# A change to a kernel

A Trainium2 kernel in raw Bass. Each change is traced through the code before it is run; then its result is given, and at the end why.

## The inputs

From the reference program:

~~~python
kernel_name = 'mk_seq_postln_d4_jaxref_r8_c8ce41'
~~~

The reference program's inputs, by name, type and shape:

~~~text
L0_attn_x: float32 [4, 512, 128]
L0_attn_QK: float32 [128, 128]
L0_attn_VO: float32 [128, 128]
L0_ffn_w1_w: float32 [512, 128]
L0_ffn_w1_s: float32 [512]
L0_ffn_w2_w: float32 [512, 128]
L0_ffn_w2_s: float32 [512]
L0_ffn_h1_w: float32 [512, 512]
L0_ffn_h1_s: float32 [512]
L0_ffn_h2_w: float32 [512, 512]
L0_ffn_h2_s: float32 [512]
L0_ffn_w3_w: float32 [128, 512]
L0_ffn_w3_s: float32 [128]
L1_attn_Wq: float32 [1024, 128]
L1_attn_Wk: float32 [256, 128]
L1_attn_Wv: float32 [256, 128]
L1_attn_Wo: float32 [128, 1024]
L1_ffn_fast_b: float32 [16, 16]
L1_ffn_w_fc: float32 [512, 128]
L1_ffn_w_proj: float32 [128, 512]
L1_ffn_u: float32 [512, 16]
L1_ffn_v: float32 [16, 128]
L1_ffn_gate: float32 []
L2_attn_W_attn: float32 [3072, 128]
L2_attn_b_attn: float32 [3072]
L2_attn_W_proj: float32 [128, 1024]
L2_attn_b_proj: float32 [128]
L2_ffn_Wg: float32 [128, 8]
L2_ffn_bg: float32 [8]
L2_ffn_W1: float32 [8, 128, 512]
L2_ffn_W2: float32 [8, 512, 128]
L2_ffn_W3: float32 [8, 128, 512]
L3_attn_Wq: float32 [128, 1024]
L3_attn_bq: float32 [1024]
L3_attn_Wk: float32 [128, 1024]
L3_attn_bk: float32 [1024]
L3_attn_Wv: float32 [128, 1024]
L3_attn_bv: float32 [1024]
L3_attn_Wo: float32 [1024, 128]
L3_attn_bo: float32 [128]
L3_ffn_router_W: float32 [128, 8]
L3_ffn_router_b: float32 [8]
L3_ffn_W1: float32 [8, 128, 512]
L3_ffn_b1: float32 [8, 512]
L3_ffn_W2: float32 [8, 512, 128]
L3_ffn_b2: float32 [8, 128]
~~~

## The kernel

This version passes the check below. Parts that the changes do not touch are left out, as marked.

~~~python
from collections import namedtuple
from contextlib import ExitStack
import numpy as np
import concourse.bass as bass
from concourse import mybir
FP32 = mybir.dt.float32
ALU = mybir.AluOpType
ACT = mybir.ActivationFunctionType
AX = mybir.AxisListType
P = 128
BATCH, T = 4, 512
NT = T // P
HID = 512
NM = HID // P
HD = 64
NH = 16
NPAIR = NH // 2
NKV = 4
NE = 8
RANK = 16
EPS = 1e-5
NEG = -1.0e38
BIG = 3.0e38
# ... lines 24 to 28 left out
OWN = 8
# ... lines 30 to 33 left out
        at, out = 0, []
# ... lines 35 to 44 left out
def transformer(nc, inp, out, last_stage=8):
    ctx = ExitStack()
    with ctx:
        def sb(name, cols, rows=P):
            return ctx.enter_context(nc.sbuf_tensor(name, [rows, cols], FP32))
        sems = []
        def sem(name):
            s = ctx.enter_context(nc.semaphore(name))
            sems.append(s)
            return s
        ident = sb("ident", P)
        ustrict = sb("ustrict", P)
        ones = sb("ones", P)
        cmask = sb("cmask", T + P)
        prio = sb("prio", NE)
        mhalf = sb("mhalf", NT)
# ... lines 61 to 67 stand in the diff
        wo1 = sb("wo1", NPAIR * P)
        wfc = sb("wfc", HID)
        wpj = sb("wpj", NM * P)
# ... lines 71 to 78 stand in the diff
        wk3 = sb("wk3", NH * HD)
# ... lines 80 to 86 stand in the diff
        b2_3 = sb("b2_3", P)
        x = sb("x", T)
        xT = sb("xT", T)
# ... lines 90 to 99 stand in the diff
            a = arena[:, top[0]:top[0] + cols]
            top[0] += cols
            assert top[0] <= AR + LENT, top[0]
            return a
# ... lines 104 to 106 left out
        w3_0 = take(NM * P)
# ... lines 108 to 111 left out
        rinv = take(NH * NT)
        PRG = [take(2 * T) for _ in range(4)]
        PR = [PRG[j // 2][:, j % 2 * T:(j % 2 + 1) * T] for j in range(NT)]
        start = top[0]
# ... lines 116 to 123 stand in the diff
        KA = take(NPAIR * T)
        PT = [take(2 * T) for _ in range(2)]
# ... lines 126 to 131 left out
        HA = take(NM * T)
# ... lines 133 to 152 left out
        AT = [take(NH * HD) for _ in range(2)]
# ... lines 154 to 161 left out
        rows = take(16)
# ... lines 163 to 167 left out
        psum = ctx.enter_context(nc.psum_tensor("psum", [P, 8, 512], FP32))
        psS = [psum[:, 0, :], psum[:, 1, :]]
# ... lines 170 to 175 stand in the diff
        early, rect, late = score_chunks()
        chunks = early + rect + late
# ... lines 178 to 188 left out
        q_out = sem("q_out")
# ... lines 190 to 193 left out
        with nc.Block() as block:
# ... lines 195 to 208 left out
            def _(act):
                def load(dst, src):
                    act.dma_start(dst, src).then_inc(weights_in, 16)
                    n_w[0] += 16
                load(wqk0[:], inp["L0_attn_QK"])
                load(wvo0[:], inp["L0_attn_VO"])
                for dst, src in ffn0_weights:
# ... lines 216 to 222 stand in the diff
                         inp["L1_attn_Wk"].rearrange("d (k c) -> d k c", c=HD))
                load(wv1[:], inp["L1_attn_Wv"])
                load(tiles(wo1[:]), inp["L1_attn_Wo"].rearrange("(k p) n -> p k n", p=P))
# ... lines 226 to 232 stand in the diff
                load(wk3[:], inp["L3_attn_Wk"])
                load(wv3[:], inp["L3_attn_Wv"])
                load(tiles(wo3[:]), inp["L3_attn_Wo"].rearrange("(k p) n -> p k n", p=P))
# ... lines 236 to 242 stand in the diff
                load(b2_3[0:NE, :], inp["L3_ffn_b2"])
                act.wait_ge(weights_in, n_w[0])
            @block.gpsimd
            def _(pool):
# ... lines 247 to 265 left out
            def _(dve):
# ... lines 267 to 294 left out
                dve.wait_ge(q_pe, NM + 1)
# ... lines 296 to 302 stand in the diff
                for m in range(NM + 1):
# ... lines 304 to 313 left out
                pe.wait_ge(lr_sb, 1)
# ... lines 315 to 321 stand in the diff
        y_out = sem("y_out")
# ... lines 323 to 338 stand in the diff
        w_in = [sem(f"w_in{j}") for j in range(NSLOT)]
        w0_in = sem("w0_in")
        def arrived(j):
            return w_in[j % NSLOT], 16 * sum(3 if i < NE else 2 for i in range(j % NSLOT, j + 1, NSLOT))
        nrm = norm_sems("norm")
        a0, a1, a2 = attn_sems("a0"), heads_sems("a1"), heads_sems("a2")
        f0, f1 = ffn_sems("f0"), ffn_sems("f1")
# ... lines 346 to 399 stand in the diff
            nc.tensor.matmul(psN[:, 0:T], wqk0[:], xT[:], start=True, stop=True).then_inc(s["q"], 1)
            pe.wait_ge(s["q_sb"], 1)
# ... lines 402 to 404 left out
            for u in range(NT):
                pe.wait_ge(s["probs"], u + 1)
                if u >= 2:
                    pe.wait_ge(s["pt"], u - 1)
# ... lines 409 to 425 stand in the diff
            nc.scalar.activation(QT, psN[:, 0:T], ACT.Copy).then_inc(s["q_sb"], 1)
            for u in range(NT):
                act.wait_ge(s["negmax"], u + 1)
                nc.scalar.activation(PR[u], psum[:, (0, 1, 6, 7)[u], :], ACT.Exp, bias=nb[:, u:u + 1],
                                     scale=float(P) ** -0.5, accum_out=rsum[:, u:u + 1]).then_inc(s["probs"], 1)
            for u in range(NT):
# ... lines 432 to 439 stand in the diff
                dve.wait_ge(s["scores"], u + 1)
                nc.vector.tensor_reduce(mx[:, u:u + 1], psum[:, (0, 1, 6, 7)[u], :], AX.X, ALU.max).then_inc(s["masked"], 1)
                dve.wait_ge(s["masked"], u + 1)
                nc.vector.tensor_scalar(nb[:, u:u + 1], mx[:, u:u + 1], -float(P) ** -0.5, None, ALU.mult)\
# ... lines 444 to 457 stand in the diff
        GX = psum[:, 4:6, :]
        GO = [psum[:, 6, :], psum[:, 7, :]]
        LX, LO = 2, 3
        class Group:
            def __init__(self, i, p0, first_unit):
                self.i, self.p0, self.u0 = i, p0, first_unit
                self.n = (i + 1) * P
                self.pairs = T // self.n
                self.end = first_unit + 2 * self.pairs
                self.queries = slice(i * P, (i + 1) * P)
# ... lines 468 to 475 left out
            return out
# ... lines 477 to 496 stand in the diff
            for j, (kind, a) in enumerate(A.fills):
                if j >= 4:
                    pe.wait_ge(s["moved"], j - 3)
# ... lines 500 to 510 left out
                if A is A2 and j == 5:
# ... lines 512 to 517 stand in the diff
                    g = A.groups[t]
                    if t >= 2:
                        pe.wait_ge(s["masked"], A.groups[t - 2].end)
# ... lines 521 to 525 left out
                    last.then_inc(s["scores"], 1)
                if 0 <= t - LX < A.ng:
# ... lines 528 to 537 stand in the diff
            if b > 0:
                pe.wait_ge(s["pt"], b)
# ... lines 540 to 548 left out
            last.then_inc(s["xt"], 1)
        def heads_values(pe, A, b):
            s, g = A.s, A.groups[b]
# ... lines 552 to 567 stand in the diff
        def heads_act(act, A):
            s = A.s
            for j, (kind, a) in enumerate(A.fills):
                act.wait_ge(s["filled"], j + 1)
                n, bias = 512, 0.0
# ... lines 573 to 575 left out
                else:
                    dst = (QA if kind == "Q" else KA)[:, a * T:(a + 1) * T]
                    if A.bias is not None:
                        c = a + (NPAIR if kind == "K" else 0)
# ... lines 580 to 585 stand in the diff
                        for half in range(2):
                            pr, u = two(PRG[t % 4])[:, half, g.cols(j)], g.u0 + 2 * j + half
                            act.wait_ge(s["masked"], u + 1)
# ... lines 589 to 591 left out
                if 0 <= b < A.ng:
# ... lines 593 to 598 left out
                    else:
                        nc.scalar.activation(two(PT[b % 2])[:, :, 0:n], GX[:, :, 0:n], ACT.Copy).then_inc(s["pt"], 1)
                b = t - LO
# ... lines 602 to 609 stand in the diff
                if t < A.ng:
# ... lines 611 to 633 left out
                if A.half_on_dve() and 0 <= b < A.ng:
                    n = A.groups[b].n * A.groups[b].pairs
                    dve.wait_ge(s["xt"], b + 1)
                    if b >= 2:
                        dve.wait_ge(s["pv"], b - 1)
                    nc.vector.tensor_copy(PT[b % 2][:, T:T + n], GX[:, 1, 0:n]).then_inc(s["pt_dve"], 1)
                b = t - LO
# ... lines 641 to 648 stand in the diff
                g = A.groups[t]
                pool.wait_ge(s["rinv"], t + 1)
                for j in range(g.pairs):
                    for half in range(2):
# ... lines 653 to 658 stand in the diff
                nc.tensor.matmul(BS[i][:, 0:(i + 1) * P], QA[0:HD, i * P:(i + 1) * P], KA[0:HD, 0:(i + 1) * P],
# ... lines 660 to 694 left out
        def prune_round(dve, i, r):
            c = (i + 1) * P
            W, K = BM[:, i * T:i * T + c], KP[:, 0:c]
# ... lines 698 to 711 left out
        def ffn0_pe(pe):
# ... lines 713 to 719 left out
                    nc.tensor.matmul(up_bank(m, j), w[:, m * P:(m + 1) * P], xT[:], start=True, stop=True).then_inc(s["up"], 1)
            for layer, (w, h) in enumerate(zip(wh_0, (HA, HB))):
                for m in range(NM):
# ... lines 723 to 728 left out
                    done = NM + layer * NM + m
                    if layer * NM + m >= 2:
                        pe.wait_ge(s["act"], done - 1)
                    for k in range(NM):
# ... lines 733 to 743 stand in the diff
                act.wait_ge(s["up"], 2 * m + 1)
                if m >= 2:
                    act.wait_ge(s["hid"], m - 1)
# ... lines 747 to 762 left out
        def ffn1_pe(pe):
            s = f1
            x_ready(pe, 3)
            for m in range(NM):
# ... lines 767 to 777 stand in the diff
                act.wait_ge(s["up"], m + 1)
                if m >= 2:
                    act.wait_ge(s["hid"], m - 1)
# ... lines 781 to 785 left out
                nc.vector.tensor_tensor(HA[:, m * T:(m + 1) * T], TMP[m % 2], psS[m % 2], ALU.mult).then_inc(s["hid"], 1)
# ... lines 787 to 802 left out
        def moe_pe(pe, s, stage, wg, top2, base):
            x_ready(pe, stage)
# ... lines 805 to 810 stand in the diff
                    last = nc.tensor.transpose(psO[0:NE, i * P:(i + 1) * P], G[:, i * NE:(i + 1) * NE], ident[:])
                last.then_inc(s["gT"], 1)
            def spread(e):
# ... lines 814 to 853 left out
                nc.tensor.matmul(psO, b2_3[0:NE, :], GT[0:NE, :], start=False, stop=True).then_inc(s["downs"], 1)
# ... lines 855 to 933 left out
                    nc.vector.tensor_tensor(HR[n % 3], TMP[n % 2], up_bank(n, 1), ALU.mult).then_inc(s["hid"], 1)
# ... lines 935 to 937 left out
                    nc.vector.tensor_tensor(HR[n % 3], TMP[n % 2], XS[e % 2], ALU.mult).then_inc(s["hid"], 1)
# ... lines 939 to 942 left out
        scratch = psum[:, 2, :]
        HB_ = NH * HD // 2
        NC = len(chunks)
# ... lines 946 to 952 stand in the diff
        V0_AT = NC - 1
# ... lines 954 to 968 left out
        def queries_on(a, ch, piece):
            k, nk, w, at = piece
# ... lines 971 to 973 left out
        def fill_qk(pe, tt, j):
            if tt > 0:
# ... lines 976 to 982 stand in the diff
                    pe.wait_ge(c3["qk_sb"], 4 * tt + 3)
# ... lines 984 to 988 left out
        def fill_v(pe, tt, j):
            c = slice(j * 512, (j + 1) * 512)
            nc.tensor.matmul(psV[:, c], xT[:, tt * P:(tt + 1) * P], wv3[:, c], start=True, stop=False)
# ... lines 992 to 1001 stand in the diff
            first = n % NC in (0, EARLY)
            for k, nk, w, at in ch.pieces:
                for j in range(nk):
                    seen = w - j if ch.ragged else w
                    for f in range(0, seen, 8):
                        rows = NH * min(8, seen - f)
# ... lines 1008 to 1018 left out
        def channel_pe(pe):
            s = c3
            x_ready(pe, 6)
            for j in range(4):
# ... lines 1023 to 1028 stand in the diff
                    if tt > 0 and c == 0:
                        pe.wait_ge(s["attn"], 2 * tt - 1)
# ... lines 1031 to 1058 left out
                if c == V0_AT and tt + 1 < NT:
                    pe.wait_ge(s["w"], tt * NC + LATE)
# ... lines 1061 to 1066 stand in the diff
                dst = (K3, Q3)[j // 2][tt % 2]
                act.wait_ge(s["qk"], 4 * tt + j + 1)
# ... lines 1069 to 1091 left out
            for n in range(NALL):
# ... lines 1093 to 1096 left out
                if c == Q0_AT and tt + 1 < NT:
                    act.wait_ge(s["qk_sb"], 4 * tt + 8)
                    act.wait_ge(s["d"], (tt + 1) * NC)
                    nc.scalar.activation(psM[0], Q3[(tt + 1) % 2][:, 0:HB_], ACT.Copy).then_inc(s["q_ps"], 1)
                if tt + 1 < NT and c in MOVE_AT:
# ... lines 1102 to 1107 stand in the diff
                tt, c = n // NC, n % NC
# ... lines 1109 to 1114 stand in the diff
                q_half = Q3[tt % 2][:, ch.half * HB_:(ch.half + 1) * HB_]
                for piece in ch.pieces:
                    k, nk, w, at = piece
# ... lines 1118 to 1123 stand in the diff
            def then(ins):
                chain[0] += 1
# ... lines 1126 to 1173 left out
            def finish(tt, half):
# ... lines 1175 to 1182 left out
                if tt >= 2:
                    dve.wait_ge(s["proj"], tt - 1)
# ... lines 1185 to 1196 stand in the diff
            subtract(0)
            subtract(1)
            for n in range(NALL):
                tt, c = n // NC, n % NC
                if tt > 0:
                    if c == MAX_0:
# ... lines 1203 to 1210 stand in the diff
                    if c == SCAN:
                        scan_keys(tt + 1)
                    if c == MAX_1:
                        maxima(tt + 1, 1)
                if n + 2 < NALL:
# ... lines 1216 to 1222 stand in the diff
                @block.sync
                def _(sp):
                    xin = inp["L0_attn_x"][bass.ds(b, 1)].rearrange("o (i p) d -> p (o i) d", p=P)
# ... lines 1226 to 1232 stand in the diff
                    y = out[bass.ds(b, 1)].rearrange("o (i p) d -> p (o i) d", p=P)
                    sp.dma_start(y, tiles(x[:])).then_inc(y_out, 16)
# ... lines 1235 to 1237 left out
                def _(pe):
                    pe.wait_ge(x_in, 16)
                    for i in range(NT):
                        last = nc.tensor.transpose(psO[:, i * P:(i + 1) * P], x[:, i * P:(i + 1) * P], ident[:])
# ... lines 1242 to 1323 stand in the diff
    import concourse.bacc as bacc
# ... lines 1325 to 1346 left out
~~~

## The check

Each version is built for the chip and then run in the instruction-level simulator with its race detector on. The run must end, and the outputs must be finite and agree with the reference within bounds. A version can fail by a data race, a semaphore race, a deadlock, NaN or inf, wrong values, a read of memory that it has not written, or a refusal by the build. The simulator fills memory that was never written with NaN and refuses most reads of bytes that still belong to an earlier tile. The race detector takes semaphore waits and drains, with what follows from them, as order. Queue order serves between TensorE's matmuls and transposes, except in the row-tile case below; on another engine it does not order a compute instruction's write after an earlier compute instruction's read, whatever the distance. It also counts as data races, when nothing orders them, two engines on one PSUM bank and 32-partition quadrant, reads included; two matmuls from different row tiles of one tiling mode into one bank and quadrant; and two Pool instructions in which different Q7 cores both read or both write the same 16 partitions, the cores being counted from each operand's start partition. A wait on an engine's compute instruction covers its earlier compute instructions. Most reads of SBUF or PSUM bytes last written under another tensor's name are refused, padding included.

## Change 1, to the kernel above

~~~diff
--- before.py
+++ after.py
@@ -61,7 +61,8 @@
         first = [sb(f"first{j}", NH * HD) for j in range(2)]
         wqk0 = sb("wqk0", P)
         wvo0 = sb("wvo0", P)
-        s_0 = sb("s_0", 4 * NM + 1)
+        s_0 = sb("s_0", 4 * NM)
+        s3_0 = sb("s3_0", P)
         wq1 = sb("wq1", NH * HD)
         wk1 = sb("wk1", NKV * P)
         wv1 = sb("wv1", NKV * HD)
@@ -71,8 +72,6 @@
         wa2 = sb("wa2", 3 * NH * HD)
         wo2 = sb("wo2", NPAIR * P)
         ba2 = sb("ba2", 3 * NPAIR)
-        bp2 = sb("bp2", 1)
-        bo2 = sb("bo2", 1)
         wg2 = sb("wg2", NE)
         bg2 = sb("bg2", NE)
         wq3 = sb("wq3", NH * HD)
@@ -80,7 +79,7 @@
         wv3 = sb("wv3", NH * HD)
         wo3 = sb("wo3", NPAIR * P)
         bqkv3 = sb("bqkv3", NH * HD)
-        bo3 = sb("bo3", 1)
+        bo = sb("bo", P)
         wg3 = sb("wg3", NE)
         bg3 = sb("bg3", NE)
         b1_3 = sb("b1_3", NE * NM)
@@ -90,10 +89,9 @@
         rT = sb("rT", T)
         stats = sb("stats", 6 * NT)
         mv = sb("mv", 2 * NT)
-        veps = sb("veps", NT)
         rstd = sb("rstd", NT)
         stream = [sb(f"stream{j}", SLOT) for j in range(NSLOT)]
-        AR, LENT = 24576, 2 * HID + 2 * NM * HID + NM * P
+        AR, LENT = 24192, 2 * HID + 2 * NM * HID + NM * P
         arena = sb("arena", AR + LENT)
         top = [AR]
         def take(cols):
@@ -116,8 +114,6 @@
         OT = take(T)
         QT = take(T)
         PT0 = take(NT * T)
-        RB = take(T)
-        RS = take(T)
         top[0] = start
         V = take(NT * NH * HD)
         QA = take(NPAIR * T)
@@ -170,6 +166,7 @@
         psT = psum[:, 2, :]
         psO = psum[:, 3, :]
         psR = [psum[:, j, 0:P] for j in (2, 5, 6, 7)]
+        A0_ROWS = [psum[:, j, 0:P] for j in (0, 1, 6, 7)]
         psN = psum[:, 4:6, :].rearrange("p a n -> p (a n)")
         def tiles(a, n=P):
             return a.rearrange("p (a n) -> p a n", n=n)
@@ -216,7 +213,7 @@
                     load(dst, src)
                 for j, name in enumerate(("w1", "w2", "h1", "h2")):
                     load(s_0[:, j * NM:(j + 1) * NM], inp[f"L0_ffn_{name}_s"])
-                load(s_0[:, 4 * NM:4 * NM + 1], inp["L0_ffn_w3_s"])
+                load(s3_0[:], inp["L0_ffn_w3_s"].partition_broadcast(P))
                 load(wq1[:], inp["L1_attn_Wq"])
                 for half in range(2):
                     load(tiles(wk1[:])[:, :, half * HD:(half + 1) * HD],
@@ -226,7 +223,7 @@
                 load(wa2[:], inp["L2_attn_W_attn"])
                 load(tiles(wo2[:]), inp["L2_attn_W_proj"].rearrange("(k p) n -> p k n", p=P))
                 load(ba2[:], inp["L2_attn_b_attn"])
-                load(bp2[:], inp["L2_attn_b_proj"])
+                load(bo[0:1, :], inp["L2_attn_b_proj"].rearrange("(o n) -> o n", o=1))
                 load(wg2[:], inp["L2_ffn_Wg"])
                 load(bg2[:], inp["L2_ffn_bg"].partition_broadcast(P))
                 load(wq3[:], inp["L3_attn_Wq"])
@@ -236,7 +233,7 @@
                 load(bqkv3[0:1, :], inp["L3_attn_bq"].rearrange("(o n) -> o n", o=1))
                 load(bqkv3[32:33, :], inp["L3_attn_bk"].rearrange("(o n) -> o n", o=1))
                 load(bqkv3[64:65, :], inp["L3_attn_bv"].rearrange("(o n) -> o n", o=1))
-                load(bo3[:], inp["L3_attn_bo"])
+                load(bo[32:33, :], inp["L3_attn_bo"].rearrange("(o n) -> o n", o=1))
                 load(wg3[:], inp["L3_ffn_router_W"])
                 load(bg3[:], inp["L3_ffn_router_b"].partition_broadcast(P))
                 load(b1_3[:], inp["L3_ffn_b1"])
@@ -296,7 +293,7 @@
                 nc.vector.tensor_tensor(wfc[:], absw, psS[0], ALU.add).then_inc(q_out, 1)
                 nc.vector.tensor_copy(wpj[:], psO).then_inc(q_out, 1)
                 dve.wait_ge(fold_pe, 1)
-                nc.vector.tensor_tensor(bo2[:], bp2[:], psN[:, 0:1], ALU.add).then_inc(q_out, 1)
+                nc.vector.tensor_tensor(bo[0:1, :], bo[0:1, :], psN[0:1, 0:P], ALU.add).then_inc(q_out, 1)
             @block.tensor
             def _(pe):
                 pe.wait_ge(consts, 12 + NE)
@@ -315,7 +312,7 @@
                 nc.tensor.matmul(psS[1], T1[0:RANK, :], uT[0:RANK, :], start=True, stop=True).then_inc(lr_pe, 1)
                 pe.wait_ge(weights_in, n_w[0])
                 for p in range(NPAIR):
-                    last = nc.tensor.matmul(psN[:, 0:1], wo2[:, p * P:(p + 1) * P], ba2[:, 2 * NPAIR + p:2 * NPAIR + p + 1],
+                    last = nc.tensor.matmul(psN[0:1, 0:P], ba2[:, 2 * NPAIR + p:2 * NPAIR + p + 1], wo2[:, p * P:(p + 1) * P],
                                      start=p == 0, stop=p == NPAIR - 1)
                 last.then_inc(fold_pe, 1)
         x_in = sem("x_in")
@@ -323,16 +320,15 @@
         first_loop_sem = len(sems) - 2
         x0 = {k: sem(f"x0_{k}") for k in ("xps", "xT")}
         def norm_sems(name):
-            return {k: sem(f"{name}_{k}") for k in ("res", "resT", "stat", "aggr", "veps", "rstd", "x", "xps", "xT")}
+            return {k: sem(f"{name}_{k}") for k in ("sum", "sumT", "stat", "aggr", "rstd", "x", "xps", "xT")}
         def attn_sems(name):
             return {k: sem(f"{name}_{k}") for k in (
-                "q", "q_sb", "scores", "masked", "negmax", "probs", "xt", "pt", "pv", "rinv", "spread", "r", "r_sb", "OT",
-                "proj")}
+                "q", "q_sb", "scores", "masked", "negmax", "probs", "xt", "pt", "pv", "rinv", "OT", "proj", "rows")}
         def heads_sems(name):
             return {k: sem(f"{name}_{k}") for k in (
-                "filled", "moved", "scores", "masked", "negmax", "probs", "rinv", "scaled", "xt", "pt", "pt_dve", "pv", "OT", "proj")}
+                "filled", "moved", "scores", "masked", "probs", "rinv", "scaled", "xt", "pt", "pt_dve", "pv", "OT", "proj", "rows")}
         def ffn_sems(name):
-            return {k: sem(f"{name}_{k}") for k in ("up", "act", "hid", "down")}
+            return {k: sem(f"{name}_{k}") for k in ("w3", "up", "act", "hid", "down")}
         def moe_sems(name):
             return {k: sem(f"{name}_{k}") for k in (
                 "logits", "route", "exp", "gates", "gT", "gT_sb", "gb", "gb_sb", "up", "act", "hid", "downs")}
@@ -346,54 +342,69 @@
         m2, m3 = moe_sems("m2"), moe_sems("m3")
         pr_ = {k: sem(f"prune_{k}") for k in ("s0", "sc", "ff", "bias", "w", "step")}
         c3 = {k: sem(f"c3_{k}") for k in (
-            "d", "e", "w", "den", "num", "attn", "proj", "qk", "qk_sb", "v", "kh", "prod", "chain", "rT",
+            "d", "e", "w", "den", "num", "attn", "proj", "qk", "qk_sb", "v", "kh", "prod", "chain", "rows",
             "own", "own_den", "own_w", "own_num", "q_ps", "neg")}
         def x_ready(eng, stage):
             if stage > 0:
-                eng.wait_ge(nrm["xT"], stage)
-        def norm_pe(pe, j):
+                eng.wait_ge(nrm["xT"], NT * stage)
+        def idle_work(bank, times):
+            for _ in range(times):
+                nc.tensor.matmul(psum[:, bank, 0:P], ident[:], ident[:], start=True, stop=True)
+        def add_x(bank, i):
+            nc.tensor.matmul(bank, xT[:, i * P:(i + 1) * P], ident[:], start=True, stop=False)
+        def of_tile(a, i):
+            return a[:, i * P:(i + 1) * P]
+        def stats_dve(dve, j, k, i, src):
             n = nrm
-            pe.wait_ge(n["res"], j + 1)
+            nc.vector.bn_stats(stats[:, 6 * i:6 * i + 6], src).then_inc(n["stat"], 1)
+            dve.wait_ge(n["stat"], NT * j + k + 1)
+            nc.vector.bn_aggr(mv[:, 2 * i:2 * i + 2], stats[:, 6 * i:6 * i + 6]).then_inc(n["aggr"], 1)
+        def rstd_pool(pool, j, k, i):
+            n = nrm
+            pool.wait_ge(n["aggr"], NT * j + k + 1)
+            nc.gpsimd.scalar_tensor_tensor(rstd[:, i:i + 1], mv[:, 2 * i + 1:2 * i + 2], EPS, mhalf[:, 0:1], ALU.add, ALU.pow)\
+                .then_inc(n["rstd"], 1)
+        def scale_dve(dve, j, k, i, src):
+            n = nrm
+            dve.wait_ge(n["rstd"], NT * j + k + 1)
+            nc.vector.tensor_scalar(of_tile(x, i), src, mv[:, 2 * i:2 * i + 1], rstd[:, i:i + 1], ALU.subtract, ALU.mult)\
+                .then_inc(n["x"], 1)
+        def back_pe(pe, j, k, i, bank):
+            n = nrm
+            pe.wait_ge(n["x"], NT * j + k + 1)
+            if k >= 2:
+                pe.wait_ge(n["xT"], NT * j + k - 1)
+            nc.tensor.transpose(psum[:, bank, 0:P], of_tile(x, i), ident[:]).then_inc(n["xps"], 1)
+        def back_act(act, j, k, i, bank):
+            n = nrm
+            act.wait_ge(n["xps"], NT * j + k + 1)
+            nc.scalar.activation(of_tile(xT, i), psum[:, bank, 0:P], ACT.Copy).then_inc(n["xT"], 1)
+        def norm_dve(dve, j, src, done):
+            for k in range(NT + 1):
+                if k < NT:
+                    done(k)
+                    stats_dve(dve, j, k, k, src[k])
+                if k > 0:
+                    scale_dve(dve, j, k - 1, k - 1, src[k - 1])
+        def norm_pool(pool, j, order=range(NT)):
+            for k, i in enumerate(order):
+                rstd_pool(pool, j, k, i)
+        def norm_pe(pe, j, banks, idle_bank, idle):
+            for k in range(NT):
+                idle_work(idle_bank, idle[k])
+                back_pe(pe, j, k, k, banks[k % 2])
+            idle_work(idle_bank, idle[NT])
+        def norm_act(act, j, banks):
+            for k in range(NT):
+                back_act(act, j, k, k, banks[k % 2])
+        def turn_pe(pe, m):
+            pe.wait_ge(nrm["sum"], m)
             for i in range(NT):
-                nc.tensor.transpose(psR[i], rT[:, i * P:(i + 1) * P], ident[:]).then_inc(n["resT"], 1)
-            for i in range(NT):
-                pe.wait_ge(n["x"], NT * j + i + 1)
-                last = nc.tensor.transpose(psO[:, i * P:(i + 1) * P], x[:, i * P:(i + 1) * P], ident[:])
-            last.then_inc(n["xps"], 1)
-        def norm_act(act, j):
-            n = nrm
-            act.wait_ge(n["xps"], j + 1)
-            nc.scalar.activation(xT[:], psO, ACT.Copy).then_inc(n["xT"], 1)
-        def norm_dve(dve, j, f, done, value, scale=None, bias=None, twice=False):
-            n = nrm
-            if f is None:
-                return norm_rows(dve, j)
-            dve.wait_ge(done, value)
-            op = ALU.mult if scale is not None else ALU.add
-            by = scale if scale is not None else bias if bias is not None else 0.0
-            if twice:
-                nc.vector.scalar_tensor_tensor(rT[:], xT[:], 2.0, f, ALU.mult, ALU.add).then_inc(n["res"], 1)
-            else:
-                nc.vector.scalar_tensor_tensor(rT[:], f, by, xT[:], op, ALU.add).then_inc(n["res"], 1)
-            norm_rows(dve, j)
-        def norm_rows(dve, j):
-            n = nrm
-            for i in range(NT):
-                dve.wait_ge(n["resT"], NT * j + i + 1)
-                nc.vector.bn_stats(stats[:, 6 * i:6 * i + 6], psR[i]).then_inc(n["stat"], 1)
-            for i in range(NT):
-                dve.wait_ge(n["stat"], NT * j + i + 1)
-                nc.vector.bn_aggr(mv[:, 2 * i:2 * i + 2], stats[:, 6 * i:6 * i + 6]).then_inc(n["aggr"], 1)
-            dve.wait_ge(n["aggr"], NT * (j + 1))
-            nc.vector.tensor_scalar(veps[:], tiles(mv[:], 2)[:, :, 1], EPS, None, ALU.add).then_inc(n["veps"], 1)
-            dve.wait_ge(n["rstd"], j + 1)
-            for i in range(NT):
-                nc.vector.tensor_scalar(x[:, i * P:(i + 1) * P], psR[i], mv[:, 2 * i:2 * i + 1],
-                                        rstd[:, i:i + 1], ALU.subtract, ALU.mult).then_inc(n["x"], 1)
-        def norm_pool(pool, j):
-            n = nrm
-            pool.wait_ge(n["veps"], j + 1)
-            nc.gpsimd.tensor_tensor(rstd[:], veps[:], mhalf[:], ALU.pow).then_inc(n["rstd"], 1)
+                nc.tensor.transpose(psR[i], of_tile(rT, i), ident[:]).then_inc(nrm["sumT"], 1)
+        def turn_dve(dve, m, times, done):
+            dve.wait_ge(*done)
+            nc.vector.scalar_tensor_tensor(rT[:], xT[:], times, psO, ALU.mult, ALU.add).then_inc(nrm["sum"], 1)
+            return lambda k: dve.wait_ge(nrm["sumT"], NT * (m - 1) + k + 1)
         def attn_pe(pe):
             s = a0
             x_ready(pe, 0)
@@ -409,17 +420,15 @@
                 for kt in range(NT):
                     last = nc.tensor.transpose(psum[:, (2, 5)[u % 2], kt * P:(kt + 1) * P], PR[u][:, kt * P:(kt + 1) * P], ident[:])
                 last.then_inc(s["xt"], 1)
-            pe.wait_ge(s["spread"], 1)
-            for i in range(NT):
-                last = nc.tensor.transpose(psN[:, i * P:(i + 1) * P], RS[:, i * P:(i + 1) * P], ident[:])
-            last.then_inc(s["r"], 1)
             pe.wait_ge(s["pt"], NT)
             for kt in range(NT):
                 last = nc.tensor.matmul(psO, x[:, kt * P:(kt + 1) * P], PT0[:, kt * T:(kt + 1) * T],
                                         start=kt == 0, stop=kt == NT - 1)
             last.then_inc(s["pv"], 1)
+            idle_work(4, 3)
             pe.wait_ge(s["OT"], 1)
-            nc.tensor.matmul(psS[0], wvo0[:], OT, start=True, stop=True).then_inc(s["proj"], 1)
+            for i in range(NT):
+                nc.tensor.matmul(A0_ROWS[i], of_tile(OT, i), wvo0[:], start=True, stop=True).then_inc(s["proj"], 1)
         def attn_act(act):
             s = a0
             act.wait_ge(s["q"], 1)
@@ -432,8 +441,8 @@
                 act.wait_ge(s["xt"], u + 1)
                 nc.scalar.activation(tiles(PT0, T)[:, :, u * P:(u + 1) * P], tiles(psum[:, (2, 5)[u % 2], :]), ACT.Copy)\
                     .then_inc(s["pt"], 1)
-            act.wait_ge(s["r"], 1)
-            nc.scalar.activation(RB, psN[:, 0:T], ACT.Copy).then_inc(s["r_sb"], 1)
+            act.wait_ge(s["pv"], 1)
+            nc.scalar.activation(OT, psO, ACT.Copy).then_inc(s["OT"], 1)
         def attn_dve(dve):
             s = a0
             for u in range(NT):
@@ -444,14 +453,13 @@
                     .then_inc(s["negmax"], 1)
             dve.wait_ge(s["probs"], NT)
             nc.vector.reciprocal(rinv[:, 0:NT], rsum[:, 0:NT]).then_inc(s["rinv"], 1)
-            dve.wait_ge(s["pv"], 1)
-            dve.wait_ge(s["r_sb"], 1)
-            nc.vector.tensor_tensor(OT, psO, RB, ALU.mult).then_inc(s["OT"], 1)
-        def attn_pool(pool):
+            dve.wait_ge(s["rinv"], 1)
+        def attn_rows_dve(dve, i):
             s = a0
-            pool.wait_ge(s["rinv"], 1)
-            nc.gpsimd.tensor_scalar(tiles(RS), rinv[:, 0:NT][:, :, None].to_broadcast([P, NT, P]), 1.0, 1.0,
-                                    ALU.mult, ALU.mult).then_inc(s["spread"], 1)
+            dve.wait_ge(s["proj"], i + 1)
+            nc.vector.scalar_tensor_tensor(of_tile(rT, i), A0_ROWS[i], rinv[:, i:i + 1], of_tile(x, i), ALU.mult, ALU.add)\
+                .then_inc(s["rows"], 1)
+            dve.wait_ge(s["rows"], i + 1)
         BS = [psum[:, j, :] for j in (0, 1, 4, 7)]
         BF = [psum[:, j, :] for j in (2, 5, 3, 6)]
         GS = [psum[:, 0:2, :], psum[:, 2:4, :]]
@@ -477,20 +485,35 @@
         def two(a):
             return a.rearrange("p (a n) -> p a n", a=2)
         class Heads:
-            def __init__(self, stage, s, order, share, wq, wk, wv, wo, bias):
+            def __init__(self, stage, s, order, share, wq, wk, wv, wo, bias, bias_out):
                 self.stage, self.s, self.order, self.share = stage, s, order, share
                 self.groups = in_groups(order)
                 self.ng = len(self.groups)
-                self.wq, self.wk, self.wv, self.wo, self.bias = wq, wk, wv, wo, bias
+                self.wq, self.wk, self.wv, self.wo, self.bias, self.bias_out = wq, wk, wv, wo, bias, bias_out
                 self.vcols = NH * HD if share == 1 else NKV * HD
                 qk = [("Q", p) for p in range(NPAIR)] + [("K", p) for p in range(NPAIR // share)]
                 qk.sort(key=lambda f: (f[1], f[0] == "K"))
                 self.fills = qk + [("V", j) for j in range(NT * max(1, self.vcols // 512))]
                 self.n_qk = len(qk)
+                last = {max(b for b, g in enumerate(self.groups) if g.i == i): k for k, i in enumerate(order)}
+                self.users = []
+                for b in range(self.ng):
+                    self.users.append(("values", b))
+                    if b - 1 in last:
+                        self.users.append(("rows", last[b - 1]))
+                self.users.append(("rows", NT - 1))
+                self.step = {k: b + 1 + LO for b, k in last.items()}
+            def bank(self, *user):
+                return GO[self.users.index(user) % 2]
+            def bank_free(self, eng, *user):
+                at = self.users.index(user)
+                if at >= 2:
+                    kind, n = self.users[at - 2]
+                    eng.wait_ge(self.s["OT" if kind == "values" else "rows"], n + 1)
             def half_on_dve(self):
                 return self.share > 1
-        A1 = Heads(2, a1, (2, 0, 1, 3), 2, wq1, wk1, wv1, wo1, None)
-        A2 = Heads(4, a2, (3, 2, 0, 1), 1, wa2[:, 0:NH * HD], wa2[:, NH * HD:2 * NH * HD], wa2[:, 2 * NH * HD:3 * NH * HD], wo2, ba2)
+        A1 = Heads(2, a1, (2, 0, 1, 3), 2, wq1, wk1, wv1, wo1, None, None)
+        A2 = Heads(4, a2, (3, 2, 0, 1), 1, wa2[:, 0:NH * HD], wa2[:, NH * HD:2 * NH * HD], wa2[:, 2 * NH * HD:3 * NH * HD], wo2, ba2, bo[0:1, :])
         def heads_pe(pe, A):
             s = A.s
             x_ready(pe, A.stage)
@@ -512,6 +535,7 @@
                     prune_sums_pe(pe)
             pe.wait_ge(s["moved"], len(A.fills))
             if A is A2:
+                idle_work(6, 16)
                 pe.wait_ge(pr_["bias"], NT)
             for t in range(A.ng + LO):
                 if t < A.ng:
@@ -528,10 +552,26 @@
                     heads_transpose(pe, A, t - LX)
                 if 0 <= t - LO < A.ng:
                     heads_values(pe, A, t - LO)
-            pe.wait_ge(s["OT"], A.ng)
+                for k in range(NT - 1):
+                    if t == A.step[k]:
+                        heads_rows(pe, A, k)
+            heads_rows(pe, A, NT - 1)
+            for k, i in enumerate(A.order):
+                if k == NT - 1:
+                    idle_work(4, 5)
+                back_pe(pe, A.stage, k, i, k % 2)
+            idle_work(4, 2)
+        def heads_rows(pe, A, k):
+            s, i = A.s, A.order[k]
+            bank = A.bank("rows", k)[:, 0:P]
+            A.bank_free(pe, "rows", k)
+            add_x(bank, i)
+            if A.bias_out is not None:
+                nc.tensor.matmul(bank, ones[0:1, :], A.bias_out, start=False, stop=False)
+            pe.wait_ge(s["OT"], max(b for b, g in enumerate(A.groups) if g.i == i) + 1)
             for p in range(NPAIR):
-                last = nc.tensor.matmul(psS[0], A.wo[:, p * P:(p + 1) * P], QA[:, p * T:(p + 1) * T],
-                                        start=p == 0, stop=p == NPAIR - 1)
+                last = nc.tensor.matmul(bank, QA[:, p * T + i * P:p * T + (i + 1) * P], of_tile(A.wo, p),
+                                        start=False, stop=p == NPAIR - 1)
             last.then_inc(s["proj"], 1)
         def heads_transpose(pe, A, b):
             s, g = A.s, A.groups[b]
@@ -552,16 +592,15 @@
             pe.wait_ge(s["pt"], b + 1)
             if A.half_on_dve():
                 pe.wait_ge(s["pt_dve"], b + 1)
-            if b >= 2:
-                pe.wait_ge(s["OT"], b - 1)
-            pt = two(PT[b % 2])
+            A.bank_free(pe, "values", b)
+            bank, pt = A.bank("values", b), two(PT[b % 2])
             for j in range(g.pairs):
                 for kt in range(g.i + 1):
                     for half in range(2):
                         p = g.p0 + j
                         head = 2 * p + half if A.share == 1 else p // 2
                         c = kt * A.vcols + head * HD
-                        last = nc.tensor.matmul(GO[b % 2][half * HD:(half + 1) * HD, j * P:(j + 1) * P], V[:, c:c + HD],
+                        last = nc.tensor.matmul(bank[half * HD:(half + 1) * HD, j * P:(j + 1) * P], V[:, c:c + HD],
                                                 pt[:, half, j * g.n + kt * P:j * g.n + (kt + 1) * P],
                                                 start=kt == 0, stop=kt == g.i)
             last.then_inc(s["pv"], 1)
@@ -580,6 +619,10 @@
                         bias = A.bias[:, c:c + 1]
                 nc.scalar.activation(dst, BF[j % 4][:, 0:n], ACT.Identity, bias=bias).then_inc(s["moved"], 1)
             for t in range(A.ng + LO):
+                for k in range(NT - 1):
+                    if t == A.step[k] + 1:
+                        act.wait_ge(s["proj"], k + 1)
+                        nc.scalar.activation(of_tile(rT, A.order[k]), A.bank("rows", k)[:, 0:P], ACT.Copy).then_inc(s["rows"], 1)
                 if t < A.ng:
                     g = A.groups[t]
                     for j in range(g.pairs):
@@ -602,8 +645,10 @@
                 if not A.half_on_dve() and 0 <= b < A.ng:
                     g = A.groups[b]
                     act.wait_ge(s["pv"], b + 1)
-                    nc.scalar.activation(tiles(QA, T)[:, g.p0:g.p0 + g.pairs, g.queries], tiles(GO[b % 2])[:, 0:g.pairs, :],
+                    nc.scalar.activation(tiles(QA, T)[:, g.p0:g.p0 + g.pairs, g.queries], tiles(A.bank("values", b))[:, 0:g.pairs, :],
                                          ACT.Copy).then_inc(s["OT"], 1)
+            for k, i in enumerate(A.order):
+                back_act(act, A.stage, k, i, k % 2)
         def heads_dve(dve, A):
             s = A.s
             for t in range(A.ng + LO):
@@ -641,8 +686,18 @@
                 if A.half_on_dve() and 0 <= b < A.ng:
                     g = A.groups[b]
                     dve.wait_ge(s["pv"], b + 1)
-                    nc.vector.tensor_copy(tiles(QA, T)[:, g.p0:g.p0 + g.pairs, g.queries], tiles(GO[b % 2])[:, 0:g.pairs, :])\
+                    nc.vector.tensor_copy(tiles(QA, T)[:, g.p0:g.p0 + g.pairs, g.queries], tiles(A.bank("values", b))[:, 0:g.pairs, :])\
                         .then_inc(s["OT"], 1)
+                for k, i in enumerate(A.order[0:NT - 1]):
+                    if t == A.step[k] + 1:
+                        dve.wait_ge(s["rows"], k + 1)
+                        stats_dve(dve, A.stage, k, i, of_tile(rT, i))
+                    if t == A.step[k] + 2:
+                        scale_dve(dve, A.stage, k, i, of_tile(rT, i))
+            k, i, rows = NT - 1, A.order[-1], A.bank("rows", NT - 1)[:, 0:P]
+            dve.wait_ge(s["proj"], NT)
+            stats_dve(dve, A.stage, k, i, rows)
+            scale_dve(dve, A.stage, k, i, rows)
         def heads_pool(pool, A):
             s = A.s
             for t in range(A.ng):
@@ -653,6 +708,10 @@
                         u = g.u0 + 2 * j + half
                         pr = two(PRG[t % 4])[:, half, g.cols(j)]
                         nc.gpsimd.tensor_scalar(pr, pr, rinv[:, u:u + 1], 1.0, ALU.mult, ALU.mult).then_inc(s["scaled"], 1)
+                for k in range(NT - 1):
+                    if t == A.step[k]:
+                        rstd_pool(pool, A.stage, k, A.order[k])
+            rstd_pool(pool, A.stage, NT - 1, A.order[-1])
         def prune_scores_pe(pe):
             pe.wait_ge(a2["moved"], 2)
             for i in range(NT):
@@ -733,11 +792,19 @@
                         last = nc.tensor.matmul(psS[m % 2], w[:, k * HID + m * P:k * HID + (m + 1) * P],
                                                 h[:, k * T:(k + 1) * T], start=k == 0, stop=k == NM - 1)
                     last.then_inc(s["up"], 1)
-            pe.wait_ge(s["act"], 3 * NM)
+            for i in range(NT):
+                add_x(psR[i], i)
+            pe.wait_ge(s["w3"], 1)
             for k in range(NM):
-                last = nc.tensor.matmul(psO, w3_0[:, k * P:(k + 1) * P], HA[:, k * T:(k + 1) * T],
-                                        start=k == 0, stop=k == NM - 1)
-            last.then_inc(s["down"], 1)
+                pe.wait_ge(s["act"], 2 * NM + k + 1)
+                for i in range(NT):
+                    last = nc.tensor.matmul(psR[i], of_tile(HA[:, k * T:(k + 1) * T], i), of_tile(w3_0, k),
+                                            start=False, stop=k == NM - 1)
+                    if k == NM - 1:
+                        last.then_inc(s["down"], 1)
+        def ffn0_pool(pool):
+            nc.gpsimd.tensor_tensor(tiles(w3_0), tiles(w3_0), s3_0[:, None, :].to_broadcast([P, NM, P]), ALU.mult)\
+                .then_inc(f0["w3"], 1)
         def ffn0_act(act):
             s = f0
             for m in range(NM):
@@ -767,11 +834,15 @@
                 if m >= 2:
                     pe.wait_ge(s["hid"], m - 1)
                 nc.tensor.matmul(psS[m % 2], wfc[:, m * P:(m + 1) * P], xT[:], start=True, stop=True).then_inc(s["up"], 1)
+            for i in range(NT):
+                add_x(psR[i], i)
             for m in range(NM):
                 pe.wait_ge(s["hid"], m + 1)
-                last = nc.tensor.matmul(psO, wpj[:, m * P:(m + 1) * P], HA[:, m * T:(m + 1) * T],
-                                        start=m == 0, stop=m == NM - 1)
-            last.then_inc(s["down"], 1)
+                for i in range(NT):
+                    last = nc.tensor.matmul(psR[i], of_tile(HA[:, m * T:(m + 1) * T], i), of_tile(wpj, m),
+                                            start=False, stop=m == NM - 1)
+                    if m == NM - 1:
+                        last.then_inc(s["down"], 1)
         def ffn1_act(act):
             s = f1
             for m in range(NM):
@@ -805,6 +876,7 @@
             for i in range(NT):
                 last = nc.tensor.matmul(psT[:, i * NE:(i + 1) * NE], xT[:, i * P:(i + 1) * P], wg[:], start=True, stop=True)
             last.then_inc(s["logits"], 1)
+            idle_work(4, 16 if top2 else 10)
             pe.wait_ge(s["gates"], 1)
             if not top2:
                 for i in range(NT):
@@ -946,7 +1018,8 @@
         NALL = NT * NC
         EARLY, LATE = len(early), len(early) + len(rect)
         Q0_AT, MAX_0, FINISH_0, V1_AT = NC - 1, 0, 3, 3
-        PROJ_AT, RESIDUAL, FINISH_1 = EARLY, EARLY + 1, EARLY + 2
+        PROJ_AT, ROWS, FINISH_1 = EARLY, EARLY + 1, EARLY + 2
+        STATS, RSTD, SCALE = EARLY + 3, EARLY + 8, EARLY + 9
         FILL_AT = {EARLY + 2 + j: j for j in range(4)}
         MOVE_AT = {c + 1: j for c, j in FILL_AT.items()}
         SCAN, MAX_1 = EARLY + 6, EARLY + 8
@@ -976,7 +1049,7 @@
                 if j == 0:
                     pe.wait_ge(c3["d"], (tt - 1) * NC + EARLY)
                     if tt > 1:
-                        pe.wait_ge(c3["rT"], tt - 1)
+                        pe.wait_ge(c3["rows"], tt - 1)
                 elif j < 3:
                     pe.wait_ge(c3["kh"], 2 * tt + j)
                 else:
@@ -992,10 +1065,12 @@
             nc.tensor.matmul(psV[:, c], ones[64:65, :], bqkv3[64:65, c], start=False, stop=True).then_inc(c3["v"], 1)
         def project_out(pe, tt):
             s = c3
+            add_x(scratch[:, 0:P], tt)
+            nc.tensor.matmul(scratch[:, 0:P], ones[32:33, :], bo[32:33, :], start=False, stop=False)
             pe.wait_ge(s["attn"], 2 * tt + 2)
             for f in range(NPAIR):
-                last = nc.tensor.matmul(scratch[:, 0:P], wo3[:, f * P:(f + 1) * P], AT[tt % 2][:, f * P:(f + 1) * P],
-                                        start=f == 0, stop=f == NPAIR - 1)
+                last = nc.tensor.matmul(scratch[:, 0:P], of_tile(AT[tt % 2], f), of_tile(wo3, f),
+                                        start=False, stop=f == NPAIR - 1)
             last.then_inc(s["proj"], 1)
         def sum_chunk(ps, buf, n):
             ch = chunks[n % NC]
@@ -1023,6 +1098,7 @@
                 fill_qk(pe, 0, j)
             fill_v(pe, 0, 0)
             pe.wait_ge(s["kh"], 2)
+            idle_work(6, 24)
             for n in range(NALL + 1):
                 tt, c = n // NC, n % NC
                 if n < NALL:
@@ -1061,6 +1137,11 @@
                     pe.wait_ge(s["own_w"], tt * PARTS + PARTS // 2)
                     fill_v(pe, tt + 1, 0)
             project_out(pe, NT - 1)
+            for tt in range(NT):
+                if tt == NT - 1:
+                    idle_work(4, 5)
+                back_pe(pe, 6, tt, tt, tt % 2)
+            idle_work(4, 2)
         def channel_act(act):
             s = c3
             def move_qk(tt, j):
@@ -1102,6 +1183,11 @@
                     move_qk(tt + 1, MOVE_AT[c])
                 if c in OWN_AT:
                     own_scores(tt, c)
+                if c == ROWS and tt > 0:
+                    act.wait_ge(s["proj"], tt)
+                    nc.scalar.activation(of_tile(rT, tt - 1), scratch[:, 0:P], ACT.Copy).then_inc(s["rows"], 1)
+            for tt in range(NT):
+                back_act(act, 6, tt, tt, tt % 2)
         def channel_pool(pool):
             s = c3
             for n in range(NALL):
@@ -1109,6 +1195,8 @@
                 ch = chunks[c]
                 if c == 0:
                     pool.wait_ge(s["qk_sb"], 4 * tt + 4)
+                if c == RSTD and tt > 0:
+                    rstd_pool(pool, 6, tt - 1, tt - 1)
                 if n >= 5:
                     pool.wait_ge(s["w"], n - 4)
                     pool.wait_ge(s["den"], n - 4)
@@ -1118,6 +1206,7 @@
                     q = queries_on(q_half, ch, piece).rearrange("p k (q h) -> p k q h", h=NH)
                     last = nc.gpsimd.tensor_tensor(of_piece(D3[n % 5], piece), q, keys_on(K3[tt % 2], k, nk, w), ALU.mult)
                 last.then_inc(s["prod"], 1)
+            rstd_pool(pool, 6, NT - 1, NT - 1)
         def channel_dve(dve):
             s = c3
             chain = [0]
@@ -1185,12 +1274,6 @@
                 nc.vector.tensor_tensor(AT[tt % 2][:, half * HB_:(half + 1) * HB_], RD, psA[half], ALU.mult)\
                     .then_inc(s["attn"], 1)
                 dve.wait_ge(s["attn"], 2 * tt + 2 - half)
-            def residual(tt):
-                t = slice(tt * P, (tt + 1) * P)
-                dve.wait_ge(s["proj"], tt + 1)
-                done = nrm["res"] if tt == NT - 1 else s["rT"]
-                nc.vector.scalar_tensor_tensor(rT[:, t], scratch[:, 0:P], bo3[:, 0:1], xT[:, t], ALU.add, ALU.add)\
-                    .then_inc(done, 1)
             scan_keys(0)
             maxima(0, 1)
             maxima(0, 0)
@@ -1203,8 +1286,11 @@
                         maxima(tt, 0)
                     if c == FINISH_0:
                         finish(tt - 1, 0)
-                    if c == RESIDUAL:
-                        residual(tt - 1)
+                    if c == STATS:
+                        dve.wait_ge(s["rows"], tt)
+                        stats_dve(dve, 6, tt - 1, tt - 1, of_tile(rT, tt - 1))
+                    if c == SCALE:
+                        scale_dve(dve, 6, tt - 1, tt - 1, of_tile(rT, tt - 1))
                 if c == FINISH_1:
                     finish(tt, 1)
                 if tt + 1 < NT:
@@ -1216,7 +1302,9 @@
                     subtract(n + 2)
                 weigh(n)
             finish(NT - 1, 0)
-            residual(NT - 1)
+            dve.wait_ge(s["proj"], NT)
+            stats_dve(dve, 6, NT - 1, NT - 1, scratch[:, 0:P])
+            scale_dve(dve, 6, NT - 1, NT - 1, scratch[:, 0:P])
         loop_sems = sems[first_loop_sem:]
         with nc.Fori(0, BATCH) as b:
             with nc.Block() as block:
@@ -1226,7 +1314,7 @@
                     sp.dma_start(tiles(x[:]), xin).then_inc(x_in, 16)
                     moe_sp(sp, ("L2_ffn_W1", "L2_ffn_W2", "L2_ffn_W3"), 0)
                     moe_sp(sp, ("L3_ffn_W1", "L3_ffn_W2"), NE)
-                    sp.wait_ge(nrm["xT"], 7)
+                    sp.wait_ge(nrm["xT"], 7 * NT)
                     for dst, src in ffn0_weights:
                         sp.dma_start(dst, src).then_inc(w0_in, 16)
                     sp.wait_ge(nrm["x"], 8 * NT)
@@ -1242,82 +1330,71 @@
                     last.then_inc(x0["xps"], 1)
                     pe.wait_ge(x0["xT"], 1)
                     attn_pe(pe)
-                    norm_pe(pe, 0)
+                    norm_pe(pe, 0, (2, 3), 4, (5, 3, 3, 3, 2))
                     ffn0_pe(pe)
-                    norm_pe(pe, 1)
+                    norm_pe(pe, 1, (3, 4), 0, (6, 2, 2, 2, 2))
                     heads_pe(pe, A1)
-                    norm_pe(pe, 2)
                     ffn1_pe(pe)
-                    norm_pe(pe, 3)
+                    norm_pe(pe, 3, (3, 4), 0, (6, 2, 2, 2, 2))
                     heads_pe(pe, A2)
-                    norm_pe(pe, 4)
                     moe_pe(pe, m2, 5, wg2, True, 0)
-                    norm_pe(pe, 5)
+                    idle_work(4, 5)
+                    turn_pe(pe, 1)
+                    norm_pe(pe, 5, (3, 4), 0, (6, 2, 2, 2, 2))
                     channel_pe(pe)
-                    norm_pe(pe, 6)
                     moe_pe(pe, m3, 7, wg3, False, NE)
-                    norm_pe(pe, 7)
+                    turn_pe(pe, 2)
                 @block.scalar
                 def _(act):
                     act.wait_ge(x0["xps"], 1)
                     nc.scalar.activation(xT[:], psO, ACT.Copy).then_inc(x0["xT"], 1)
                     attn_act(act)
-                    norm_act(act, 0)
+                    norm_act(act, 0, (2, 3))
                     ffn0_act(act)
-                    norm_act(act, 1)
+                    norm_act(act, 1, (3, 4))
                     heads_act(act, A1)
-                    norm_act(act, 2)
                     ffn1_act(act)
-                    norm_act(act, 3)
+                    norm_act(act, 3, (3, 4))
                     heads_act(act, A2)
-                    norm_act(act, 4)
                     moe_act(act, m2, True)
-                    norm_act(act, 5)
+                    norm_act(act, 5, (3, 4))
                     channel_act(act)
-                    norm_act(act, 6)
                     moe_act(act, m3, False)
-                    norm_act(act, 7)
                 @block.vector
                 def _(dve):
                     attn_dve(dve)
-                    norm_dve(dve, 0, psS[0], a0["proj"], 1)
+                    norm_dve(dve, 0, [of_tile(rT, i) for i in range(NT)], lambda k: attn_rows_dve(dve, k))
                     ffn0_dve(dve)
-                    norm_dve(dve, 1, psO, f0["down"], 1, scale=s_0[:, 4 * NM:4 * NM + 1])
+                    norm_dve(dve, 1, psR, lambda k: dve.wait_ge(f0["down"], k + 1))
                     heads_dve(dve, A1)
-                    norm_dve(dve, 2, psS[0], a1["proj"], 1)
                     ffn1_dve(dve)
-                    norm_dve(dve, 3, psO, f1["down"], 1)
+                    norm_dve(dve, 3, psR, lambda k: dve.wait_ge(f1["down"], k + 1))
                     prune_dve(dve)
                     heads_dve(dve, A2)
-                    norm_dve(dve, 4, psS[0], a2["proj"], 1, bias=bo2[:, 0:1])
                     moe_dve(dve, m2, bg2, True)
-                    norm_dve(dve, 5, psO, m2["downs"], NE * NM, twice=True)
+                    norm_dve(dve, 5, psR, turn_dve(dve, 1, 2.0, (m2["downs"], NE * NM)))
                     channel_dve(dve)
-                    norm_dve(dve, 6, None, None, 0)
                     moe_dve(dve, m3, bg3, False)
-                    norm_dve(dve, 7, psO, m3["downs"], NE * NM + 1)
+                    norm_dve(dve, 7, psR, turn_dve(dve, 2, 1.0, (m3["downs"], NE * NM + 1)))
                 @block.gpsimd
                 def _(pool):
-                    attn_pool(pool)
+                    ffn0_pool(pool)
                     norm_pool(pool, 0)
                     norm_pool(pool, 1)
                     heads_pool(pool, A1)
-                    norm_pool(pool, 2)
                     norm_pool(pool, 3)
                     prune_pool(pool)
                     heads_pool(pool, A2)
-                    norm_pool(pool, 4)
                     norm_pool(pool, 5)
                     channel_pool(pool)
-                    norm_pool(pool, 6)
                     norm_pool(pool, 7)
             for s_ in loop_sems:
                 nc.sync.sem_clear(s_)
             nc.all_engine_barrier()
 _TRANSPOSED = ["L0_ffn_w1_w", "L0_ffn_w2_w", "L0_ffn_h1_w", "L0_ffn_h2_w", "L0_ffn_w3_w", "L1_attn_Wq", "L1_attn_Wk",
                "L1_attn_Wv", "L1_attn_Wo", "L1_ffn_u", "L1_ffn_fast_b", "L2_attn_W_attn", "L2_attn_W_proj"]
-_BY_FEATURE_TILE = ["L0_ffn_w1_s", "L0_ffn_w2_s", "L0_ffn_h1_s", "L0_ffn_h2_s", "L0_ffn_w3_s", "L2_attn_b_attn",
-                    "L2_attn_b_proj", "L3_attn_bo", "L3_ffn_b1"]
+_BY_FEATURE_TILE = ["L0_ffn_w1_s", "L0_ffn_w2_s", "L0_ffn_h1_s", "L0_ffn_h2_s", "L2_attn_b_attn",
+                    "L3_ffn_b1"]
 _BY_CHANNEL = ["L3_attn_Wq", "L3_attn_bq", "L3_attn_Wk", "L3_attn_bk", "L3_attn_Wv", "L3_attn_bv"]
 _LAST_FIRST = ["L3_attn_Wq", "L3_attn_bq"]
 def kernel(**inputs):
~~~

### Trace

1. Diff in order.
- Setup: `s_0` loses a column. `s3_0` and `bo` are new. `bp2`, `bo2`, `bo3`, `veps`, `RB`, `RS` go. `AR` is 24192. `A0_ROWS` names banks 0, 1, 6, 7.
- Loads: `s3_0` by broadcast, `bo` rows 0 and 32. The bias fold runs with operands swapped.
- Semaphores: norm, attn, heads, ffn and c3 sets renamed.
- Norm becomes per tile: stats, aggr, Pool rstd, scale, transpose back, copy. `turn_*` serves MoE. `idle_work` is added.
- Attention, ffn0 and ffn1 project straight into rows. `w3_0` is scaled by Pool.
- Heads: bank list `users`, rows matmuls, interleaved norm.
- Channel: `project_out` in rows, ACT copy, interleaved norm.
- Loop: call order, SP waits 28, host lists.

2. Space and semaphores. Columns: +127 (`s_0`, `s3_0`), −2, +127 (`bo`), −4, arena −384, so SBUF shrinks by 136 columns. Semaphores: norm 9 to 8, attn 15 to 13, heads 14 and 14, ffn +1 twice: net −1. Whether each arena phase still fits depends on takes that are left out. Nothing printed overruns.

3. Fold. The matmul has lhsT `ba2` column [128,1], rhs `wo2` tile [128,128], and output `psN[0:1, 0:P]`. DVE adds it to `bo[0:1]` after `fold_pe`, and PE signals that only after all weights landed. Row 0 has its writer, and row 32 is its own load. One PSUM input, which the Trainium skill's PSUM page allows. Closed.

4. Norm chain. Is `mv`, `stats` or `rstd` rewritten without order? `bn_aggr` waits `stat`. Pool waits `aggr` NT*j+k+1. `scale_dve` waits `rstd`. PE waits `x`, ACT waits `xps`, and the next phase waits `xT` at 4*stage. For j=1, k=0 the counts are 5. At j=7, k=3 `x` reaches 32, which SP awaits. Within one iteration, each next write of `mv` follows a wait that reaches back through `xT` to the previous scale. The new Pool operation takes only SBUF operands and computes (var+eps)^-0.5 with `mhalf`. Closed.

5. Attention. `OT_i.T @ wvo0` gives query rows, so `rinv[:, i]` fits per partition, and `x_i` is the residual. Banks 0, 1, 6, 7 were read by DVE and by ACT's Exp; PE waited `probs` through 4, and those follow `negmax`. Can the scale overwrite `x` while PE reads it as V? DVE waits `proj`, issued after the pv matmuls, so no. Norm 0 transposes use banks 2 and 3, after `pt` 4 and `OT` 1. Idle bank 4 was freed by `q_sb`.

6. ffn0. Pool writes `w3_0` in place once per iteration. Is it scaled twice on a later one? `LENT` has exactly 2*HID + 2*NM*HID + NM*P, the five ffn0 weights, and SP reloads `ffn0_weights` after `xT` 28. So it starts fresh; the lines holding the final `w0_in` wait are left out. PE waits `w3` 1. `act` at 2*NM+k+1 is 9..12, as `HA` tiles finish. `add_x` opens banks 2, 5, 6, 7 with start=True and all later matmuls accumulate: one group per bank. `down` reaches 4. Idle bank 0 in norm 1 is `psS[0]`, whose readers are covered by `act` 12.

7. Heads banks. Groups: order (2,0,1,3) gives b 0-7, 8-9, 10-13, 14-21, ng 22. `last` = {7:0, 9:1, 13:2, 21:3}; steps 11, 13, 17, 25. Users: v0..v8, r0, v9, v10, r1, v11..v14, r2, v15..v21, r3. At t=11 PE issues v8 then r0: same order. r0 is index 9, bank 7, and waits v7's `OT` 8. v10, index 11, waits `rows` 1. r1, index 12, waits v9. Step 25 falls outside range(25), so r3 comes after the loop as listed. For A2, steps are 11, 19, 21; r2 waits v17, and v20 waits `rows` 3. The reader calls use `A.bank` with the same names. Closed.

8. Heads deadlock? ACT copies r0 at t=12 after `proj` 1, which PE issues at t=11 and which needs OT 8, from t=10. Pool at t=11 scales group 11 first, then waits `aggr`, which DVE gives at t=12. PE's t=12 transposes b=10, already scaled, so DVE arrives. A2's last in-loop rstd is at t=21 < 22 and its scale at t=23 < 25. No cycle.

9. Heads memory. `xT` is overwritten only by `back_act` after `xps`, behind every `add_x`. `rT` tile: ACT writes, DVE waits `rows`. The last tile is read from bank 7, and ffn1 touches bank 7 only after `xT` 12. Transposes back use banks 0 and 1, whose score readers are covered by the `pt` and `OT` waits. `idle_work(6, 16)` comes after all `moved`, so bank 6's reader is done. Where the prune sums sit is left out, but bank 6 is in the rotating fill set.

10. MoE. `turn_dve` waits all `downs`, writes `rT`, `sum` 1; PE turns it into psR, with `sumT` 1..4, then 5..8 on the second. Norm 5 reuses bank 3 after `sum`. ffn1 matches step 6, with `hid` in place of `act`.

11. Channel. `add_x(scratch...)` now precedes the `attn` wait. Does anything order it after ACT's reads of scratch? At tile tt, c=EARLY, PE has waited products that follow Pool's `qk_sb` 4tt+4, covering ACT's moves. The rows copy: `fill_qk` waits `rows`. For tile 3 there is no fill, yet the weighted sums follow ACT exps issued after ROWS. The exact sum waits are in left-out lines, but the last sums need weights made from those exps.

12. Channel progress. ACT at EARLY+1 waits `proj`, which needs `finish(tt-1, 0)` at c=3 on DVE. STATS is EARLY+3. Pool at EARLY+8 runs at most about four chunks ahead. SCALE at EARLY+9 is one past `MAX_1`; the chunk count is left out. `idle_work(6, 24)` follows `fill_v`; where `psV` lies is left out, and no printed line puts it in bank 6. Bias rows at partition 32 match `ones[32:33]`, in the style of the existing fill at 64. `wo3` is now the moving operand, giving [q, n].

13. Host lists: `w3_s`, `b_proj` and `bo` are dropped from feature tiling and read as vectors. Their handling is left out.

14. Weighing. No printed line yields a fault. The riskiest new access is `add_x` into scratch before the `attn` wait; the `rows` wait in `fill_qk` and the product and weight chain close it. What remains are unseen arena sizes and channel banks. The forecast is a pass.

Verdict before the run: it passes the check (chance of passing: 77 in 100).

### Result

The version was refused by the build.

~~~text
ValueError: I-8566: Engine Pool is invalid for TensorScalarPtr instruction. Must be DVE. A scalar_tensor_tensor runs only on the Vector engine (DVE), and the compiler refuses the program. Use nc.vector.scalar_tensor_tensor
  line 1379, in transformer: @block.gpsimd
  line 1382, in _: norm_pool(pool, 0)
  line 391, in norm_pool: rstd_pool(pool, j, k, i)
  line 365, in rstd_pool: nc.gpsimd.scalar_tensor_tensor(rstd[:, i:i + 1], mv[:, 2 * i + 1:2 * i + 2], EPS, mhalf[:, 0:1], ALU.add, ALU.pow)\
~~~

## Trying a fix

The message says that `scalar_tensor_tensor` is legal only on the Vector engine. Change 1 issues it on Pool in `rstd_pool`, at line 365 of the failing version, first reached through `norm_pool(pool, 0)`. The line fuses the addition of `EPS` to the variance with the power by `mhalf`. Before the change, DVE did the addition and Pool did the power with `tensor_tensor`. A repair can keep the per-tile Pool step but use forms that Pool accepts: `tensor_scalar` for the addition, then `tensor_tensor` for the power. The second reads what the first wrote, so it needs a semaphore wait. Mending `rstd_pool` covers all its callers. Moving the step to DVE would undo the Pool handoff. No other printed Pool line uses the refused form.

~~~diff
--- before.py
+++ after.py
@@ -321,5 +321,5 @@
         x0 = {k: sem(f"x0_{k}") for k in ("xps", "xT")}
         def norm_sems(name):
-            return {k: sem(f"{name}_{k}") for k in ("sum", "sumT", "stat", "aggr", "rstd", "x", "xps", "xT")}
+            return {k: sem(f"{name}_{k}") for k in ("sum", "sumT", "stat", "aggr", "veps", "rstd", "x", "xps", "xT")}
         def attn_sems(name):
             return {k: sem(f"{name}_{k}") for k in (
@@ -363,5 +363,8 @@
             n = nrm
             pool.wait_ge(n["aggr"], NT * j + k + 1)
-            nc.gpsimd.scalar_tensor_tensor(rstd[:, i:i + 1], mv[:, 2 * i + 1:2 * i + 2], EPS, mhalf[:, 0:1], ALU.add, ALU.pow)\
+            nc.gpsimd.tensor_scalar(rstd[:, i:i + 1], mv[:, 2 * i + 1:2 * i + 2], EPS, 1.0, ALU.add, ALU.mult)\
+                .then_inc(n["veps"], 1)
+            pool.wait_ge(n["veps"], NT * j + k + 1)
+            nc.gpsimd.tensor_tensor(rstd[:, i:i + 1], rstd[:, i:i + 1], mhalf[:, 0:1], ALU.pow)\
                 .then_inc(n["rstd"], 1)
         def scale_dve(dve, j, k, i, src):
~~~

Both replacement forms already appear on Pool in the version that passed. The sum lands in the `rstd` column, and the `veps` wait orders the power after it. Eight stages of four tiles make the count `NT * j + k + 1` exact. DVE still waits for `rstd`, which only the power raises. The extra semaphore brings the total back to the passing version's. The remaining risk is a second fault that the build refusal hid, in the rearranged banks or left-out lines. Chance of passing: 80 in 100.

The patched version passed the check.

The run confirms that the build accepts the two Pool instructions and that the `veps` wait is enough for the race detector; the patched version was not run on a chip. The patch cures the fault. It gives up the fused single instruction for one more Pool instruction and a wait. Adding `EPS` on the Vector engine, as before the change, is another place to mend. "Both replacement forms already appear" is true of the opcodes, but no printed `nc.gpsimd.tensor_scalar` there adds.

## Why change 1 failed

The rule comes from the build: the pair of engine and instruction has to be legal, whatever its operands and waits. No semaphore count or timing takes part. Before the change these lines were protected by the split. `tensor_scalar` on the Vector engine made the sum, and Pool was left with `tensor_tensor`, a form that it accepts.

On a chip. The build refuses this version, so no program exists and nothing reaches a chip.

The trace in hindsight. Step 4 went wrong. It says "The new Pool operation takes only SBUF operands and computes (var+eps)^-0.5 with `mhalf`. Closed." It checked memory and arithmetic and took for granted that Pool may run the instruction at all. Step 1 had already reduced the edit to "Pool rstd", which hides the opcode.

The diff gives a warning, though not the rule. The Pool line removed from `norm_pool` was `nc.gpsimd.tensor_tensor`, and every other printed `scalar_tensor_tensor` is on `nc.vector`. The other printed Pool compute calls are only `tensor_tensor` and `tensor_scalar`. That pattern would have marked this as the one new pair of engine and instruction.

Step 14 then said "No printed line yields a fault", which is false, since the refused line is printed in the diff. It named `add_x` into scratch as the riskiest access and passed over this one. The patched version keeps that access as it was and passes. The column count of −136, the net of one semaphore fewer, and the group and bank indices of step 7 recount correctly.

To carry over. When a change moves or fuses work on the Pool engine, check that the exact instruction is allowed there, apart from its operands and arithmetic: a `scalar_tensor_tensor` must be on the Vector engine, while the patched version builds with `tensor_scalar` and `tensor_tensor` on Pool.
